# A change to a kernel

A Trainium2 kernel in Tile for eight cores. Each change is traced through the code before it is run; then its result is given, and at the end why.

## The inputs

From the reference program:

~~~python
kernel_name = 'mk_xattn_ffn_d2_seqx_r4_dc2b4e'
~~~

The reference program's inputs, by name, type and shape, before any split over the cores:

~~~text
x: bfloat16 [8, 256, 256]
ctx_1024: bfloat16 [8, 256, 256]
L0_xattn_Wq: bfloat16 [256, 256]
L0_xattn_bq: bfloat16 [256]
L0_xattn_Wk: bfloat16 [256, 256]
L0_xattn_bk: bfloat16 [256]
L0_xattn_Wv: bfloat16 [256, 256]
L0_xattn_bv: bfloat16 [256]
L0_xattn_Wo: bfloat16 [256, 256]
L0_xattn_bo: bfloat16 [256]
L0_ffn_router_weight: bfloat16 [8, 256]
L0_ffn_w1: bfloat16 [8, 512, 256]
L0_ffn_w2: bfloat16 [8, 256, 256]
L1_xattn_Wq: bfloat16 [256, 256]
L1_xattn_bq: bfloat16 [256]
L1_xattn_Wk: bfloat16 [256, 256]
L1_xattn_bk: bfloat16 [256]
L1_xattn_Wv: bfloat16 [256, 256]
L1_xattn_bv: bfloat16 [256]
L1_ffn_router_w: bfloat16 [8, 256]
L1_ffn_actor_w1: bfloat16 [50, 256]
L1_ffn_actor_b1: bfloat16 [50]
L1_ffn_actor_w2: bfloat16 [6, 50]
L1_ffn_actor_b2: bfloat16 [6]
L1_ffn_gate_w: bfloat16 [8, 672, 256]
L1_ffn_up_w: bfloat16 [8, 672, 256]
L1_ffn_down_w: bfloat16 [8, 256, 672]
~~~

## The kernel

This version passes the check below.

~~~python
import concourse.bass as bass
from concourse import mybir
from concourse.masks import make_identity
BF = mybir.dt.bfloat16
H16 = mybir.dt.float16
F = mybir.dt.float32
A = mybir.ActivationFunctionType
AX = mybir.AxisListType
OP = mybir.AluOpType
EPS = 1e-5
RG = [list(range(8))]
def input_shard_spec():
    b = ("core_a", "core_b", "hbm")
    return {"x": (b, None, None), "ctx_1024": (b, None, None)}
def kernel(tc, ins, outs):
    nc = tc.nc
    from contextlib import ExitStack
    with ExitStack() as es:
        cst = es.enter_context(tc.sbuf_pool(name="cst", bufs=1))
        class Stream:
            pass
        S = []
        for t in range(2):
            st = Stream()
            st.t = t
            st.wk = es.enter_context(tc.sbuf_pool(name=f"wk{t}", bufs=1))
            st.wk4 = es.enter_context(tc.sbuf_pool(name=f"wq{t}", bufs=4))
            st.wk8 = es.enter_context(tc.sbuf_pool(name=f"wr{t}", bufs=7))
            st.lg = es.enter_context(tc.psum_pool(name=f"plg{t}", bufs=1))
            S.append(st)
        U = [es.enter_context(tc.psum_pool(name=f"pun{i}", bufs=1)) for i in range(4)]
        tr = es.enter_context(tc.psum_pool(name="ptr", bufs=1))
        pfl = es.enter_context(tc.psum_pool(name="pfl", bufs=1))
        es.enter_context(tc.manual_schedule())
        busy = [None, None]
        used = [0, 0, 0, 0, 0]
        def bank(pool, name, dt=F, own2=False):
            if isinstance(pool, int):
                own = [0, 1] if pool == 0 else [2, 3]
                if busy[1 - pool] is None and not own2:
                    own = [0, 1, 2, 3]
                i = min(own, key=lambda j: used[j])
                used[4] += 1
                used[i] = used[4]
                pool = U[i]
            return pool.tile([128, 512 if dt == F else 1024], dt, tag="b", name=name)
        def full(name):
            ap = ins[name]
            return ap[tuple(slice(None) for _ in ap.shape)]
        def fl2(ap):
            return ap.rearrange("p a b -> p (a b)")
        W = {}
        P0, P1 = "L0_xattn_", "L1_xattn_"
        def mkw(key, eng):
            W[key] = cst.tile([128, 3, 256], BF, name=key)
            eng.memset(W[key][:, 2, :], 0.0)
        def loadw(key, bias, eng, eng2):
            t = W[key]
            eng.dma_start(out=t[:, 0:2, :], in_=full(key).rearrange("(k p) n -> p k n", p=128))
            eng2.dma_start(out=t[0:1, 2, :], in_=full(bias).unsqueeze(0))
        ident1 = cst.tile([128, 1], H16, name="ident1")
        nc.gpsimd.memset(ident1[:], 1.0)
        zer = cst.tile([128, 128], H16, name="zer")
        nc.vector.memset(zer[:], 1.0)
        flb = [None]
        def fill(n, cols=128):
            if flb[0] == "off":
                return
            if flb[0] is None:
                flb[0] = bank(pfl, "flb")
            for _ in range(n):
                nc.tensor.matmul(flb[0][:, 0:cols], zer[:], zer[:, 0:cols], start=True, stop=True, skip_group_check=True)
        ident = cst.tile([128, 128], H16, name="ident")
        make_identity(nc, ident[:])
        xb = cst.tile([128, 2, 256], BF, name="xb")
        ctxT = cst.tile([128, 2, 256], BF, name="ctxT")
        nc.sync.dma_start_transpose(out=ctxT[:], in_=full("ctx_1024").rearrange("o s h -> (o s) h"))
        nc.scalar.dma_start(out=xb[:], in_=full("x").rearrange("o (t p) h -> p (o t) h", p=128))
        VA = {}
        for l in range(2):
            S[l].qb = cst.tile([128, 4, 4, 128], H16, name=f"qb{l}")
            nc.vector.memset(S[l].qb[:].rearrange("p a b c -> p (a b c)"), 0.0)
            VA[l] = cst.tile([128, 2, 16, 17], H16, name=f"VA{l}")
            nc.gpsimd.memset(VA[l][:, :, :, 16:17], 1.0)
        for k in ("Wk", "Wq", "Wv", "Wo"):
            mkw(P0 + k, nc.gpsimd)
        loadw(P0 + "Wk", P0 + "bk", nc.scalar, nc.gpsimd)
        loadw(P0 + "Wq", P0 + "bq", nc.scalar, nc.gpsimd)
        loadw(P0 + "Wv", P0 + "bv", nc.sync, nc.gpsimd)
        loadw(P0 + "Wo", P0 + "bo", nc.sync, nc.gpsimd)
        ones = cst.tile([128, 256], BF, name="ones")
        mhalf = cst.tile([128, 1], F, name="mhalf")
        nc.vector.memset(mhalf[:], -0.5)
        QW, KW, KT = {}, {}, {}
        for l in range(2):
            KW[l] = cst.tile([128, 3, 16, 32], BF, name=f"WkP{l}")
            QW[l] = cst.tile([128, 3, 16, 32], BF, name=f"WqP{l}")
        nc.vector.memset(KW[0][:], 0.0)
        nc.vector.memset(QW[0][:], 0.0)
        nc.vector.memset(ones[:], 1.0)
        w1T, w2T, gT, uT, dT = [], [], [], [], []
        w1f = full("L0_ffn_w1").rearrange("e i h -> (e i) h")
        w2f = full("L0_ffn_w2").rearrange("e h i -> (e h) i")
        gf = full("L1_ffn_gate_w").rearrange("e i h -> (e i) h")
        uf = full("L1_ffn_up_w").rearrange("e i h -> (e i) h")
        df = full("L1_ffn_down_w").rearrange("e h i -> (e h) i")
        def ldT(lst, name, shape, src):
            t = cst.tile(shape, BF, name=f"{name}{len(lst)}")
            nc.sync.dma_start_transpose(out=t[:], in_=src)
            lst.append(t)
        for c in range(4):
            ldT(w1T, "w1T", [128, 2, 1024], w1f[c * 1024:(c + 1) * 1024, :])
            if c % 2 == 0:
                ldT(w2T, "w2T", [128, 2, 1024], w2f[c * 512:c * 512 + 1024, :])
        for c in range(4):
            ldT(gT, "gT", [128, 2, 1344], gf[c * 1344:(c + 1) * 1344, :])
            ldT(uT, "uT", [128, 2, 1344], uf[c * 1344:(c + 1) * 1344, :])
            ldT(dT, "dT", [128, 5, 512], df[c * 512:(c + 1) * 512, 0:640])
        def prep_pads(l, eng, nm):
            dst = (KW if nm == "k" else QW)[l]
            eng.tensor_copy(dst[:, :, :, 0:16], W[f"L{l}_xattn_W{nm}"][:].rearrange("p k (h d) -> p k h d", d=16))
            eng.memset(dst[0:1, 2, :, 16:17], 4.0 if nm == "k" else (-3.0, -4.0)[l])
        def kv_k(l, pool, gp, dve=False):
            if gp == 0:
                KT[l] = cst.tile([128, 4, 256], H16, name=f"KT{l}")
            pt = bank(pool, "kps")
            for gi in range(2):
                g = gp * 2 + gi
                for k in range(3):
                    nc.tensor.matmul(pt[:, gi * 256:(gi + 1) * 256], fl2(KW[l][:, k, 4 * g:4 * g + 4, :]), ctxT[:, k, :] if k < 2 else ones[:], start=(k == 0), stop=(k == 2))
                    if gi * 3 + k < 5:
                        yield
            o = fl2(KT[l][:, 2 * gp:2 * gp + 2, :])
            if dve:
                nc.vector.tensor_scalar(out=o, in0=pt[:], scalar1=0.25, scalar2=None, op0=OP.mult)
            else:
                nc.scalar.activation(o, pt[:], A.Copy, scale=0.25)
            yield
        def kv_v(l, pool):
            va = VA[l]
            pt = bank(pool, "vps")
            for kb in range(2):
                for k in range(3):
                    nc.tensor.matmul(pt[:, kb * 256:(kb + 1) * 256], ctxT[:, k, kb * 128:(kb + 1) * 128] if k < 2 else ones[:, 0:128], W[f"L{l}_xattn_Wv"][:, k, :], start=(k == 0), stop=(k == 2))
                    if kb * 3 + k < 5:
                        yield
            nc.vector.tensor_copy(va[:, :, :, 0:16], pt[:].rearrange("p (k h d) -> p k h d", k=2, d=16))
            yield
        def kv1():
            flb[0] = "off"
            yield from kv_k(1, pfl, 0, True)
            yield from kv_k(1, pfl, 1, True)
            yield from kv_v(1, pfl)
            flb[0] = None
            yield
            prep_router()
            yield
            while True:
                fill(2)
                yield
        tab = ["exp"]
        tiny = cst.tile([128, 1], F, name="tiny")
        def table(name):
            if tab[0] != name:
                nc.scalar.activation(tiny[:], mhalf[:], A.Exp if name == "exp" else A.Silu)
                tab[0] = name
        def evac(o, i, dve):
            if dve:
                nc.vector.tensor_copy(o, i)
            else:
                nc.scalar.activation(o, i, A.Copy)
        rcs = cst.tile([128, 2, 2, 16], F, name="rcs")
        flag = cst.tile([1, 1], mybir.dt.int32, name="flag")
        def safe():
            ok = cst.tile([128, 2, 2, 16], F, name="ok")
            okl = cst.tile([128, 2, 2, 16], F, name="okl")
            for l, lo, hi in ((0, 0.005, 6e4), (1, 0.005, 6e4)):
                nc.vector.tensor_scalar(out=okl[:, l], in0=rcs[:, l], scalar1=1 / hi, scalar2=None, op0=OP.is_gt)
                nc.vector.scalar_tensor_tensor(out=ok[:, l], in0=rcs[:, l], scalar=1 / lo, in1=okl[:, l], op0=OP.is_lt, op1=OP.mult)
            yield
            om = cst.tile([128, 1], F, name="om")
            nc.vector.tensor_reduce(out=om[:], in_=ok[:].rearrange("p a b c -> p (a b c)"), axis=AX.X, op=OP.min)
            omh = cst.tile([128, 1], H16, name="omh")
            nc.vector.tensor_copy(omh[:], om[:])
            yield
            flb[0] = "off"
            fp = bank(pfl, "flagps")
            nc.tensor.matmul(fp[0:1, 0:1], omh[:], ident1[:], start=True, stop=True)
            yield
            nc.vector.tensor_scalar(out=flag[:], in0=fp[0:1, 0:1], scalar1=-1.0, scalar2=128.0, op0=OP.mult, op1=OP.add)
            yield
        def g_max(l, s):
            nm = s.wk.tile([128, 16, 32], H16, name="nm")
            nc.vector.memset(nm[:], 0.0)
            q1 = s.wk.tile([128, 512], F, name="q1")
            nc.vector.tensor_copy(q1[:], s.qps[:])
            for h in range(16):
                sb = bank(s.t, "smax")
                nc.tensor.matmul(sb[:, 0:256], s.qb[:, h // 4, h % 4, :], KT[l][:, h // 4, :], start=True, stop=True)
                nc.vector.tensor_reduce(out=nm[:, h, 16:17], in_=sb[:, 0:256], axis=AX.X, op=OP.max, negate=True)
                yield 0.6
            pt = bank(tr, "nmT", H16)
            for g in range(4):
                nc.tensor.transpose(pt[:, g * 128:(g + 1) * 128], fl2(nm[:, 4 * g:4 * g + 4, :]), ident[:])
            nc.vector.tensor_tensor(out=q1[:], in0=q1[:], in1=pt[:, 0:512], op=OP.add)
            spread(s, q1, True)
            yield 0.6
        def g_ln(s, src, tag, dve=False, tb=None):
            wk = s.wk
            st = wk.tile([128, 6], F, name="st")
            mv = wk.tile([128, 2], F, name="mv")
            nc.vector.bn_stats(st[:], src)
            yield 0.45
            nc.vector.bn_aggr(mv[:], st[:])
            rstd = wk.tile([128, 1], F, name="rstd")
            nc.vector.tensor_scalar(out=mv[:, 1:2], in0=mv[:, 1:2], scalar1=EPS, scalar2=None, op0=OP.add)
            nc.gpsimd.tensor_tensor(out=rstd[:], in0=mv[:, 1:2], in1=mhalf[:], op=OP.pow)
            yield 0.95
            xn = wk.tile([128, 256], H16, name="xn")
            nc.vector.tensor_scalar(out=xn[:], in0=src, scalar1=mv[:, 0:1], scalar2=rstd[:], op0=OP.subtract, op1=OP.mult)
            yield 0.4
            pt = bank(tb or tr, "xTps", H16)
            for k in range(2):
                nc.tensor.transpose(pt[:, k * 128:(k + 1) * 128], xn[:, k * 128:(k + 1) * 128], ident[:])
            s.hT = wk.tile([128, 2, 128], H16, name="hT" + tag)
            evac(fl2(s.hT[:]), pt[:, 0:256], dve)
            yield 0.7
        def spread(s, ps, dve):
            for j in range(4):
                r = slice(32 * j, 32 * j + 32)
                evac(s.qb[r, :, j, :], ps[r, 0:512].rearrange("p (g t) -> p g t", t=128), j % 2 == 0 if dve is None else dve)
        def g_q(l, s, dve=None):
            qps = bank(tr, "qps")
            for g in range(4):
                for k in range(3):
                    nc.tensor.matmul(qps[:, g * 128:(g + 1) * 128], fl2(QW[l][:, k, 4 * g:4 * g + 4, :]), s.hT[:, k, :] if k < 2 else ones[:, 0:128], start=(k == 0), stop=(k == 2))
            s.qps = qps
            spread(s, qps, dve)
            yield 1.4
        def g_attn(l, s, ahead, side=None, npc=3):
            ops = s.ops = bank(s.lg, "ops")
            sbs = {}
            def scores(b):
                g, kb = b // 2, b % 2
                sb = sbs[b] = bank(s.t, "st", own2=(l == 1))
                nc.tensor.matmul(sb[:], KT[l][:, g, kb * 128:(kb + 1) * 128], s.qb[:, g, :, :].rearrange("p j t -> p (j t)"), start=True, stop=True)
            for b in range(ahead):
                scores(b)
            yield 0.4
            for b in range(8):
                g, kb = b // 2, b % 2
                E = s.wk4.tile([128, 4, 128], H16, name="E")
                nc.scalar.activation(fl2(E[:]), sbs[b][:], A.Exp)
                if b + ahead < 8:
                    scores(b + ahead)
                elif busy[1 - s.t] is None:
                    fill(4)
                if side is not None:
                    for _ in range(npc):
                        next(side, None)
                elif busy[1 - s.t] is None:
                    fill(2)
                for j in range(4):
                    h = 4 * g + j
                    nc.tensor.matmul(ops[:, h * 17:h * 17 + 17], E[:, j, :], VA[l][:, kb, h, :], start=(b == 0 and j == 0), stop=(kb == 1), skip_group_check=True)
                yield 0.5
        def g_norm(l, s, src, dve=False):
            wk = s.wk
            ov = s.ops[:, 0:272].rearrange("p (h d) -> p h d", d=17)
            rc = rcs[:, l, s.t, :]
            nc.vector.reciprocal(rc, ov[:, :, 16])
            yield 0.3
            rcb = rc.unsqueeze(2).to_broadcast([128, 16, 16])
            xo = wk.tile([128, 256], F, name=f"xo{l}")
            cx = wk.tile([128, 256], H16 if l == 0 else F, name=f"cx{l}")
            nc.vector.tensor_tensor(out=cx[:].rearrange("p (h d) -> p h d", d=16), in0=ov[:, :, 0:16], in1=rcb, op=OP.mult)
            if l == 0:
                yield 0.5
                pt = bank(tr, "cTps", H16)
                for k in range(2):
                    nc.tensor.transpose(pt[:, k * 128:(k + 1) * 128], cx[:, k * 128:(k + 1) * 128], ident[:])
                cT = wk.tile([128, 2, 128], H16, name="cT")
                evac(fl2(cT[:]), pt[:, 0:256], dve)
                yield 0.8
                po = bank(tr, "wops")
                for k in range(3):
                    nc.tensor.matmul(po[:, 0:256], cT[:, k, :] if k < 2 else ones[:, 0:128], W["L0_xattn_Wo"][:, k, :], start=(k == 0), stop=(k == 2))
                nc.vector.tensor_tensor(out=xo[:], in0=po[:, 0:256], in1=src, op=OP.add)
                yield 0.8
            else:
                nc.vector.tensor_tensor(out=xo[:], in0=cx[:], in1=src, op=OP.add)
                yield 0.8
            s.x = xo[:]
        rT, aT, dL = [], {}, []
        tri = cst.tile([128, 8, 8], F, name="tri")
        rwn = cst.tile([8, 2, 256], BF, name="rwn")
        aw1n = cst.tile([50, 256], BF, name="aw1n")
        aw2n = cst.tile([6, 50], BF, name="aw2n")
        dn = cst.tile([128, 2, 8, 32], BF, name="dn")
        identb = cst.tile([128, 128], BF, name="identb")
        b1z = cst.tile([128, 56], BF, name="b1z")
        def loads2():
            g = nc.gpsimd
            g.dma_start(out=rwn[:, 0, :], in_=full("L0_ffn_router_weight"))
            g.dma_start(out=rwn[:, 1, :], in_=full("L1_ffn_router_w"))
            g.dma_start(out=aw1n[:], in_=full("L1_ffn_actor_w1"))
            g.dma_start(out=aw2n[:], in_=full("L1_ffn_actor_w2"))
            for k in "kvq":
                mkw(P1 + "W" + k, g)
                loadw(P1 + "W" + k, P1 + "b" + k, g, g)
            g.memset(tri[:], 0.0)
            for e in range(1, 8):
                g.memset(tri[:, e, 0:e], 1.0)
            g.memset(KW[1][:], 0.0)
            prep_pads(1, g, "k")
            g.memset(QW[1][:], 0.0)
            g.memset(b1z[:], 0.0)
        def loads3():
            g = nc.gpsimd
            prep_pads(1, g, "q")
            for b in range(2):
                g.dma_start(out=dn[:, b], in_=df[:, 640:672].rearrange("(e b p) i -> b p e i", b=2, p=128)[b])
            g.dma_start(out=b1z[0:1, 0:50], in_=full("L1_ffn_actor_b1").unsqueeze(0))
            g.dma_start(out=b1z[0:1, 50:56], in_=full("L1_ffn_actor_b2").unsqueeze(0))
        def prep_router():
            pt = bank(tr, "rwps", BF)
            for l in range(2):
                for k in range(2):
                    nc.tensor.transpose(pt[:, (2 * l + k) * 8:(2 * l + k) * 8 + 8], rwn[:, l, k * 128:(k + 1) * 128], identb[0:8, 0:8])
            for k in range(2):
                nc.tensor.transpose(pt[:, 64 + 64 * k:64 + 64 * k + 50], aw1n[:, k * 128:(k + 1) * 128], identb[0:50, 0:50])
            nc.tensor.transpose(pt[0:50, 256:262], aw2n[:], identb[0:6, 0:6])
            r = cst.tile([128, 4, 8], BF, name="rT")
            nc.vector.tensor_copy(fl2(r[:]), pt[:, 0:32])
            rT.append(r)
            a1 = cst.tile([128, 2, 50], BF, name="a1T")
            nc.vector.tensor_copy(a1[:], pt[:, 64:192].rearrange("p (k a) -> p k a", k=2)[:, :, 0:50])
            a2 = cst.tile([50, 6], BF, name="a2T")
            nc.vector.tensor_scalar(out=a2[:], in0=pt[0:50, 256:262], scalar1=0.5, scalar2=None, op0=OP.mult)
            aT["1"], aT["2"] = a1, a2
        def prep_dl():
            pt = bank(tr, "dlps", BF)
            for gq in range(2):
                for b in range(2):
                    nc.tensor.transpose(pt[:, (gq * 2 + b) * 128:(gq * 2 + b) * 128 + 128], fl2(dn[:, b, 4 * gq:4 * gq + 4, :]), identb[:])
            d = cst.tile([128, 2, 256], BF, name="dL")
            nc.vector.tensor_copy(fl2(d[:]), pt[:, 0:512])
            dL.append(d)
        def bcast(s):
            sch = s.wk.tile([128, 8], H16, name="sch")
            nc.vector.tensor_copy(sch[:], s.sc[:])
            yield
            sb8 = s.wk.tile([128, 8, 128], H16, name="sb8")
            for hf in range(2):
                bp = bank(tr, "bps")
                for ei in range(4):
                    nc.tensor.matmul(bp[:, ei * 128:(ei + 1) * 128], sch[:, hf * 4 + ei:hf * 4 + ei + 1].to_broadcast([128, 128]), ident[:], start=True, stop=True)
                nc.scalar.activation(fl2(sb8[:, hf * 4:hf * 4 + 4, :]), bp[:], A.Copy)
                yield
            s.sb8 = sb8
            yield
        def g_router(l, s):
            wk, hT = s.wk, s.hT
            lp = bank(tr, "lps")
            for k in range(2):
                nc.tensor.matmul(lp[:, 0:8], hT[:, k, :], rT[0][:, 2 * l + k, :], start=(k == 0), stop=(k == 1))
            lg = wk.tile([128, 8], F, name="lg")
            nc.vector.tensor_copy(lg[:], lp[:, 0:8])
            yield
            if l == 1:
                ap = bank(tr, "aps")
                for k in range(2):
                    nc.tensor.matmul(ap[0:50, 0:128], aT["1"][:, k, :], hT[:, k, :], start=(k == 0), stop=False)
                nc.tensor.matmul(ap[0:50, 0:128], b1z[:, 0:50], ones[:, 0:128], start=False, stop=True)
            m8 = wk.tile([128, 1], F, name="m8")
            nc.vector.tensor_reduce(out=m8[:], in_=lg[:], axis=AX.X, op=OP.max)
            gt = wk.tile([128, 8, 8], F, name="gt")
            eq = wk.tile([128, 8, 8], F, name="eq")
            lj = lg[:].unsqueeze(1).to_broadcast([128, 8, 8])
            le = lg[:].unsqueeze(2).to_broadcast([128, 8, 8])
            nc.vector.tensor_tensor(out=eq[:], in0=lj, in1=le, op=OP.is_equal)
            nc.vector.tensor_tensor(out=gt[:], in0=lj, in1=le, op=OP.is_gt)
            nc.gpsimd.tensor_tensor(out=eq[:], in0=eq[:], in1=tri[:], op=OP.mult)
            nc.gpsimd.tensor_tensor(out=gt[:], in0=gt[:], in1=eq[:], op=OP.add)
            ld = wk.tile([128, 8], F, name="ld")
            nc.vector.tensor_scalar(out=ld[:], in0=lg[:], scalar1=m8[:], scalar2=None, op0=OP.subtract)
            yield
            th = wk.tile([128, 8], F, name="th")
            nc.scalar.activation(th[:], ld[:], A.Tanh, scale=0.5)
            if l == 1:
                ax = wk.tile([50, 128], F, name="ax")
                nc.vector.tensor_copy(ax[:], ap[0:50, 0:128])
                a2 = wk.tile([50, 128], F, name="a2")
                nc.gpsimd.tensor_tensor(out=a2[:], in0=ax[:], in1=ax[:], op=OP.mult)
                nc.gpsimd.tensor_scalar(out=a2[:], in0=a2[:], scalar1=0.044715, scalar2=1.0, op0=OP.mult, op1=OP.add)
                nc.gpsimd.tensor_tensor(out=a2[:], in0=a2[:], in1=ax[:], op=OP.mult)
            yield
            dd = wk.tile([128, 8], F, name="dd")
            rk = wk.tile([128, 8], F, name="rk")
            nc.vector.tensor_scalar(out=dd[:], in0=th[:], scalar1=-1.0, scalar2=1.0, op0=OP.mult, op1=OP.add)
            nc.vector.tensor_reduce(out=rk[:], in_=gt[:], axis=AX.X, op=OP.add)
            nc.vector.reciprocal(dd[:], dd[:])
            yield
            ex = wk.tile([128, 8], F, name="ex")
            nc.vector.scalar_tensor_tensor(out=ex[:], in0=th[:], scalar=1.0, in1=dd[:], op0=OP.add, op1=OP.mult)
            cb = wk.tile([128, 8], F, name="cb")
            sm = wk.tile([128, 1], F, name="sm")
            rsm = wk.tile([128, 1], F, name="rsm")
            sc = wk.tile([128, 8], F, name="sc")
            if l == 0:
                yield
                nc.vector.scalar_tensor_tensor(out=cb[:], in0=rk[:], scalar=1.5, in1=ex[:], op0=OP.is_lt, op1=OP.mult)
                yield
                nc.vector.tensor_reduce(out=sm[:], in_=cb[:], axis=AX.X, op=OP.add)
                nc.vector.reciprocal(rsm[:], sm[:])
                nc.vector.tensor_scalar(out=sc[:], in0=cb[:], scalar1=rsm[:], scalar2=None, op0=OP.mult)
                s.sc = sc
                yield from bcast(s)
                return
            nc.scalar.activation(a2[:], a2[:], A.Tanh, scale=0.7978845608028654)
            yield
            nc.vector.tensor_reduce(out=sm[:], in_=ex[:], axis=AX.X, op=OP.add)
            ag = wk.tile([50, 128], H16, name="ag")
            nc.vector.scalar_tensor_tensor(out=ag[:], in0=a2[:], scalar=1.0, in1=ax[:], op0=OP.add, op1=OP.mult)
            al = wk.tile([128, 8], F, name="al")
            nc.gpsimd.memset(al[:], -1e30)
            nc.vector.reciprocal(rsm[:], sm[:])
            yield
            ap = bank(tr, "alps")
            nc.tensor.matmul(ap[:, 0:6], ag[:], aT["2"][:], start=True, stop=False)
            nc.tensor.matmul(ap[:, 0:6], ones[:, 0:128], b1z[:, 50:56], start=False, stop=True)
            yield
            nc.vector.tensor_scalar(out=al[:, 0:6], in0=ap[:, 0:6], scalar1=-30.0, scalar2=30.0, op0=OP.max, op1=OP.min)
            yield
            mx = wk.tile([128, 8], F, name="mx")
            mi = wk.tile([128, 8], mybir.dt.uint32, name="mi")
            nc.vector.max(mx[:], al[:])
            nc.vector.max_index(mi[:], mx[:], al[:])
            yield
            kf = wk.tile([128, 1], F, name="kf")
            nc.vector.tensor_copy(kf[:], mi[:, 0:1])
            nc.vector.scalar_tensor_tensor(out=cb[:], in0=rk[:], scalar=kf[:], in1=ex[:], op0=OP.is_le, op1=OP.mult)
            nc.vector.tensor_scalar(out=sc[:], in0=cb[:], scalar1=rsm[:], scalar2=None, op0=OP.mult)
            s.sc = sc
            yield from bcast(s)
            scr = wk.tile([128, 8, 32], H16, name="scr")
            nc.gpsimd.tensor_copy(scr[:], sc[:].unsqueeze(2).to_broadcast([128, 8, 32]))
            yield
            yield
            bp = bank(tr, "bp")
            for gq in range(2):
                nc.tensor.matmul(bp[:, gq * 128:gq * 128 + 128], fl2(scr[:, 4 * gq:4 * gq + 4, :]), ident[:], start=True, stop=True)
            yield
            s.sbc = wk.tile([128, 256], H16, name="sbc")
            nc.scalar.activation(s.sbc[:], bp[:, 0:256], A.Copy)
        def mgu(l, e, b):
            if l == 0:
                c = (e % 2) * 512 + b * 128
                w = w1T[e // 2]
                return [w[:, k, c:c + 128] for k in range(2)], [w[:, k, c + 256:c + 384] for k in range(2)], w2T[e // 4][:, b, (e % 4) * 256:(e % 4) * 256 + 256]
            c, ei = e // 2, e % 2
            o = ei * 672 + b * 128
            return [gT[c][:, k, o:o + 128] for k in range(2)], [uT[c][:, k, o:o + 128] for k in range(2)], dT[c][:, b, ei * 256:ei * 256 + 256]
        def act(s_, ps, tanh):
            a = s_.wk8.tile([128, 256], H16, name="a")
            s = s_.wk4.tile([128, 256], H16, name="s")
            if not tanh:
                nc.scalar.activation(s[:], ps[:, 0:256], A.Silu)
                nc.vector.tensor_tensor(out=a[:], in0=s[:], in1=ps[:, 256:512], op=OP.mult)
            else:
                nc.scalar.activation(s[:], ps[:, 0:256], A.Tanh, scale=0.5)
                p = s_.wk4.tile([128, 256], H16, name="p")
                nc.vector.scalar_tensor_tensor(out=p[:], in0=s[:], scalar=1.0, in1=ps[:, 0:256], op0=OP.add, op1=OP.mult)
                nc.vector.scalar_tensor_tensor(out=a[:], in0=p[:], scalar=0.5, in1=ps[:, 256:512], op0=OP.mult, op1=OP.mult)
            return a
        def g_units(l, s, dst):
            hT, src = s.hT, s.x
            rg = g_router(l, s)
            next(rg)
            nbk = 2 if l == 0 else 5
            s.sc = s.sb8 = None
            blocks = [(e, b) for e in range(8) for b in range(nbk)]
            nu = len(blocks) // 2
            As, wss = {}, {}
            todo, pend = [], []
            y = []
            def scale(u):
                a, e0, e1 = As[u], blocks[2 * u][0], blocks[2 * u + 1][0]
                sb = s.sb8[:, e0:e0 + 1, :].to_broadcast([128, 2, 128]) if e0 == e1 else s.sb8[:, e0:e1 + 1, :]
                a2 = s.wk8.tile([128, 2, 128], H16, name="a2s")
                nc.gpsimd.tensor_tensor(out=a2[:], in0=a[:].rearrange("p (b t) -> p b t", b=2), in1=sb, op=OP.mult)
                As[u] = a2
            def down(u):
                if not y:
                    y.append(bank(s.lg, "y"))
                for ii in range(2):
                    nc.tensor.matmul(y[0][:, 0:256], As[u][:, ii, :], wss[u][ii][2], start=(u == 0 and ii == 0), stop=(l == 0 and u == nu - 1 and ii == 1))
            for u in range(nu):
                ps = bank(s.t, "gu")
                ws = wss[u] = [mgu(l, *blocks[2 * u + ii]) for ii in range(2)]
                for wi in range(2):
                    for ii in range(2):
                        c = wi * 256 + ii * 128
                        for k in range(2):
                            nc.tensor.matmul(ps[:, c:c + 128], ws[ii][wi][k], hT[:, k, :], start=(k == 0), stop=(k == 1))
                As[u] = act(s, ps, tab[0] == "exp")
                next(rg, None)
                for _ in range(2):
                    if pend and (len(pend) > 2 or len(todo) > 4):
                        down(pend.pop(0))
                if s.sb8 is not None:
                    for _ in range(2):
                        if len(todo) > 0:
                            scale(todo[0])
                            pend.append(todo.pop(0))
                todo.append(u)
                yield (0.8 if l == 0 else 0.7)
                if s.sb8 is None:
                    next(rg, None)
            for _ in rg:
                pass
            if l == 1:
                ps = bank(s.t, "gul")
                for gq in range(2):
                    for ei in range(4):
                        e = 4 * gq + ei
                        c, o = e // 2, (e % 2) * 672 + 640
                        r = slice(32 * ei, 32 * ei + 32)
                        for wi, w in enumerate((gT, uT)):
                            sl = slice(wi * 256 + gq * 128, wi * 256 + gq * 128 + 128)
                            for k in range(2):
                                nc.tensor.matmul(ps[r, sl], w[c][:, k, o:o + 32], hT[:, k, :], start=(k == 0), stop=(k == 1), tile_position=(0, 32 * ei), skip_group_check=True)
                a = act(s, ps, tab[0] == "exp")
            for u in todo:
                scale(u)
                pend.append(u)
            if l == 1:
                a2 = s.wk.tile([128, 256], H16, name="aL")
                nc.vector.tensor_tensor(out=a2[:], in0=a[:], in1=s.sbc[:], op=OP.mult)
            for u in pend:
                down(u)
            if l == 1:
                for gq in range(2):
                    nc.tensor.matmul(y[0][:, 0:256], a2[:, gq * 128:gq * 128 + 128], dL[0][:, gq, :], start=False, stop=(gq == 1))
            nc.vector.tensor_tensor(out=dst, in0=y[0][:, 0:256], in1=src, op=OP.add)
            s.x = dst
            yield 0.8
        mine = cst.tile([128, 2, 256], BF, name="mine")
        every = cst.tile([128, 8, 512], BF, name="every")
        def wide(s, g):
            busy[s.t] = "wide"
            yield from g
            busy[s.t] = None
        def chain(s, g):
            for d in g:
                if busy[1 - s.t] is None:
                    fill(int(NFC * d))
                yield d
        NFC = 10
        def seg(*gens):
            clk = [0.0] * len(gens)
            live = [True] * len(gens)
            while live[0]:
                i = min((i for i in range(len(gens)) if live[i]), key=lambda i: clk[i])
                try:
                    clk[i] += next(gens[i])
                except StopIteration:
                    live[i] = False
        def cat(*gens):
            for g in gens:
                yield from g() if callable(g) else g
        def slow(g):
            for _ in g:
                yield 1.5
        def do(f):
            def g():
                f()
                return
                yield
            return g
        A_, B_ = S
        fill(70)
        lnA, lnB = g_ln(A_, xb[:, 0, :], "a", True), g_ln(B_, xb[:, 1, :], "a", True, B_.lg)
        next(lnA)
        next(lnB)
        next(lnA)
        next(lnB)
        prep_pads(0, nc.vector, "k")
        next(lnA)
        for _ in kv_k(0, U[0], 0):
            pass
        next(lnA)
        prep_pads(0, nc.vector, "q")
        for _ in kv_k(0, U[1], 1):
            pass
        next(lnB)
        for _ in kv_v(0, U[2]):
            pass
        for _ in g_q(0, A_):
            pass
        loads2()
        next(lnB)
        nc.vector.tensor_copy(identb[:], ident[:])
        fill(8)
        def rest():
            for _ in range(2):
                yield
            prep_router()
        x2 = [s.wk.tile([128, 256], F, name="x2") for s in S]
        g = wide(A_, g_attn(0, A_, 3))
        next(g)
        for _ in g_q(0, B_, True):
            pass
        for _ in g:
            pass
        ca = cat(lambda: chain(A_, g_norm(0, A_, xb[:, 0, :], True)), lambda: chain(A_, g_ln(A_, A_.x, "m", True)))
        cb_ = wide(B_, g_attn(0, B_, 3, kv1()))
        seg(cb_, ca)
        table("silu")
        loads3()
        cb_ = cat(lambda: chain(B_, g_norm(0, B_, xb[:, 1, :])), lambda: chain(B_, g_ln(B_, B_.x, "m")))
        seg(ca, cb_)
        ua = wide(A_, g_units(0, A_, x2[0][:]))
        seg(ua, cb_)
        for _ in cb_:
            pass
        ca = cat(lambda: chain(A_, g_ln(A_, A_.x, "a")), do(lambda: table("exp")), lambda: chain(A_, g_q(1, A_)), lambda: wide(A_, g_attn(1, A_, 2)),
                 lambda: chain(A_, g_norm(1, A_, A_.x)), do(prep_dl), lambda: chain(A_, g_ln(A_, A_.x, "m")))
        ub = wide(B_, g_units(0, B_, x2[1][:]))
        seg(ub, ca)
        cb_ = cat(lambda: chain(B_, g_ln(B_, B_.x, "a")), lambda: chain(B_, g_q(1, B_)), lambda: wide(B_, g_attn(1, B_, 2)),
                  do(lambda: table("silu")), lambda: chain(B_, g_norm(1, B_, B_.x)), lambda: chain(B_, g_ln(B_, B_.x, "m")))
        seg(ca, cb_)
        ua = wide(A_, g_units(1, A_, mine[:, 0, :]))
        sf = safe()
        seg(cb_, ua)
        ub = wide(B_, g_units(1, B_, mine[:, 1, :]))
        seg(ub, ua, slow(sf))
        for _ in ua:
            pass
        fv = nc.values_load(flag[0:1, 0:1], min_val=0, max_val=128)
        with tc.If(fv > 0):
            busy[0] = busy[1] = "again"
            tab[0] = "exp"
            for s in S:
                s.x = xb[:, s.t, :]
                for l in range(2):
                    dst = x2[s.t][:] if l == 0 else mine[:, s.t, :]
                    for f in (lambda: g_ln(s, s.x, "a"), lambda: g_q(l, s), lambda: g_max(l, s), lambda: g_attn(l, s, 1),
                              lambda: g_norm(l, s, s.x), lambda: g_ln(s, s.x, "m"), lambda: g_units(l, s, dst)):
                        for _ in f():
                            pass
        mf = mine[:].rearrange("p t h -> p (t h)")
        with tc.collective(replica_groups=RG, shared_outs=[every[:]], sems=1) as cc:
            (recv,) = cc.sems
            inc = cc.remote_dma_broadcast_einops(every[:], mf, remote_sem=recv, repeat="R p f -> S p R f")
            cc.wait_inc(recv, inc, acquire=[every[:]])
        o = outs[0][:, :, :].rearrange("r (t p) h -> p r t h", p=128)
        ev = every[:].rearrange("p r (t h) -> p r t h", t=2)
        for t in range(2):
            (nc.sync if t == 0 else nc.scalar).dma_start(out=o[:, :, t, :], in_=ev[:, :, t, :])
~~~

## The check

Each version is built for the chip and then run in the instruction-level simulator with its race detector on. The run must end, and the outputs must be finite and agree with the reference within bounds. A version can fail by a data race, a semaphore race, a deadlock, NaN or inf, wrong values, a read of memory that it has not written, or a refusal by the build. The simulator fills memory that was never written with NaN and refuses most reads of bytes that still belong to an earlier tile. Tile gives a tile its slot at its first write; tiles of one tag take their slots in the order in which the code first writes them, while other ready work may be reordered; a deadlock over slots is found when the kernel is built. The race detector takes semaphore waits and drains, with what follows from them, as order. Queue order serves between TensorE's matmuls and transposes, except in the row-tile case below; on another engine it does not order a compute instruction's write after an earlier compute instruction's read, whatever the distance. It also counts as data races, when nothing orders them, two engines on one PSUM bank and 32-partition quadrant, reads included; two matmuls from different row tiles of one tiling mode into one bank and quadrant; and two Pool instructions in which different Q7 cores both read or both write the same 16 partitions, the cores being counted from each operand's start partition. A wait on an engine's compute instruction covers its earlier compute instructions. Most reads of SBUF or PSUM bytes last written under another tensor's name are refused, padding included.

## Change 1, to the kernel above

~~~diff
--- before.py
+++ after.py
@@ -148,16 +148,15 @@
             yield
         def kv1():
             flb[0] = "off"
-            yield from kv_k(1, pfl, 0, True)
-            yield from kv_k(1, pfl, 1, True)
+            for gp in range(2):
+                yield from kv_k(1, pfl, gp, True)
+                for _ in range(3):
+                    yield
             yield from kv_v(1, pfl)
             flb[0] = None
             yield
             prep_router()
             yield
-            while True:
-                fill(2)
-                yield
         tab = ["exp"]
         tiny = cst.tile([128, 1], F, name="tiny")
         def table(name):
@@ -196,7 +195,7 @@
             nc.vector.tensor_copy(q1[:], s.qps[:])
             for h in range(16):
                 sb = bank(s.t, "smax")
-                nc.tensor.matmul(sb[:, 0:256], s.qb[:, h // 4, h % 4, :], KT[l][:, h // 4, :], start=True, stop=True)
+                nc.tensor.matmul(sb[:, 0:256], s.qb[:, h % 4, h // 4, :], KT[l][:, h // 4, :], start=True, stop=True)
                 nc.vector.tensor_reduce(out=nm[:, h, 16:17], in_=sb[:, 0:256], axis=AX.X, op=OP.max, negate=True)
                 yield 0.6
             pt = bank(tr, "nmT", H16)
@@ -215,55 +214,68 @@
             rstd = wk.tile([128, 1], F, name="rstd")
             nc.vector.tensor_scalar(out=mv[:, 1:2], in0=mv[:, 1:2], scalar1=EPS, scalar2=None, op0=OP.add)
             nc.gpsimd.tensor_tensor(out=rstd[:], in0=mv[:, 1:2], in1=mhalf[:], op=OP.pow)
-            yield 0.95
+            yield 1.15
             xn = wk.tile([128, 256], H16, name="xn")
             nc.vector.tensor_scalar(out=xn[:], in0=src, scalar1=mv[:, 0:1], scalar2=rstd[:], op0=OP.subtract, op1=OP.mult)
-            yield 0.4
+            yield 0.45
             pt = bank(tb or tr, "xTps", H16)
             for k in range(2):
                 nc.tensor.transpose(pt[:, k * 128:(k + 1) * 128], xn[:, k * 128:(k + 1) * 128], ident[:])
+            yield 0.3
             s.hT = wk.tile([128, 2, 128], H16, name="hT" + tag)
             evac(fl2(s.hT[:]), pt[:, 0:256], dve)
-            yield 0.7
+            yield 0.4
         def spread(s, ps, dve):
             for j in range(4):
                 r = slice(32 * j, 32 * j + 32)
-                evac(s.qb[r, :, j, :], ps[r, 0:512].rearrange("p (g t) -> p g t", t=128), j % 2 == 0 if dve is None else dve)
+                evac(s.qb[r, j, :, :].rearrange("p g t -> p (g t)"), ps[r, 0:512], j % 2 == 0 if dve is None else dve)
         def g_q(l, s, dve=None):
             qps = bank(tr, "qps")
             for g in range(4):
                 for k in range(3):
                     nc.tensor.matmul(qps[:, g * 128:(g + 1) * 128], fl2(QW[l][:, k, 4 * g:4 * g + 4, :]), s.hT[:, k, :] if k < 2 else ones[:, 0:128], start=(k == 0), stop=(k == 2))
             s.qps = qps
+            yield 0.9
             spread(s, qps, dve)
-            yield 1.4
+            yield 1.3
         def g_attn(l, s, ahead, side=None, npc=3):
             ops = s.ops = bank(s.lg, "ops")
             sbs = {}
             def scores(b):
                 g, kb = b // 2, b % 2
                 sb = sbs[b] = bank(s.t, "st", own2=(l == 1))
-                nc.tensor.matmul(sb[:], KT[l][:, g, kb * 128:(kb + 1) * 128], s.qb[:, g, :, :].rearrange("p j t -> p (j t)"), start=True, stop=True)
+                nc.tensor.matmul(sb[:].rearrange("p (j t) -> p j t", j=4), KT[l][:, g, kb * 128:(kb + 1) * 128], s.qb[:, :, g, :], start=True, stop=True)
             for b in range(ahead):
                 scores(b)
             yield 0.4
+            Es = {}
+            def av(b):
+                g, kb = b // 2, b % 2
+                for j in range(4):
+                    h = 4 * g + j
+                    nc.tensor.matmul(ops[:, h * 17:h * 17 + 17], Es[b][:, j, :], VA[l][:, kb, h, :], start=(b == 0 and j == 0), stop=(kb == 1), skip_group_check=True)
             for b in range(8):
-                g, kb = b // 2, b % 2
-                E = s.wk4.tile([128, 4, 128], H16, name="E")
-                nc.scalar.activation(fl2(E[:]), sbs[b][:], A.Exp)
+                Es[b] = s.wk4.tile([128, 4, 128], H16, name="E")
+                nc.scalar.activation(fl2(Es[b][:]), sbs[b][:], A.Exp)
+                if b:
+                    av(b - 1)
                 if b + ahead < 8:
                     scores(b + ahead)
                 elif busy[1 - s.t] is None:
                     fill(4)
                 if side is not None:
                     for _ in range(npc):
-                        next(side, None)
+                        if next(side, "end") == "end":
+                            fill(1)
                 elif busy[1 - s.t] is None:
                     fill(2)
-                for j in range(4):
-                    h = 4 * g + j
-                    nc.tensor.matmul(ops[:, h * 17:h * 17 + 17], E[:, j, :], VA[l][:, kb, h, :], start=(b == 0 and j == 0), stop=(kb == 1), skip_group_check=True)
                 yield 0.5
+            for _ in side or ():
+                pass
+            if busy[1 - s.t] is None:
+                fill(6)
+            av(7)
+            yield 0.3
         def g_norm(l, s, src, dve=False):
             wk = s.wk
             ov = s.ops[:, 0:272].rearrange("p (h d) -> p h d", d=17)
@@ -279,14 +291,16 @@
                 pt = bank(tr, "cTps", H16)
                 for k in range(2):
                     nc.tensor.transpose(pt[:, k * 128:(k + 1) * 128], cx[:, k * 128:(k + 1) * 128], ident[:])
+                yield 0.3
                 cT = wk.tile([128, 2, 128], H16, name="cT")
                 evac(fl2(cT[:]), pt[:, 0:256], dve)
-                yield 0.8
+                yield 0.4
                 po = bank(tr, "wops")
                 for k in range(3):
                     nc.tensor.matmul(po[:, 0:256], cT[:, k, :] if k < 2 else ones[:, 0:128], W["L0_xattn_Wo"][:, k, :], start=(k == 0), stop=(k == 2))
+                yield 0.5
                 nc.vector.tensor_tensor(out=xo[:], in0=po[:, 0:256], in1=src, op=OP.add)
-                yield 0.8
+                yield 0.5
             else:
                 nc.vector.tensor_tensor(out=xo[:], in0=cx[:], in1=src, op=OP.add)
                 yield 0.8
@@ -461,14 +475,19 @@
             c, ei = e // 2, e % 2
             o = ei * 672 + b * 128
             return [gT[c][:, k, o:o + 128] for k in range(2)], [uT[c][:, k, o:o + 128] for k in range(2)], dT[c][:, b, ei * 256:ei * 256 + 256]
-        def act(s_, ps, tanh):
-            a = s_.wk8.tile([128, 256], H16, name="a")
+        def sig(s_, ps, tanh):
             s = s_.wk4.tile([128, 256], H16, name="s")
             if not tanh:
                 nc.scalar.activation(s[:], ps[:, 0:256], A.Silu)
+            else:
+                nc.scalar.activation(s[:], ps[:, 0:256], A.Tanh, scale=0.5)
+            return s, ps, tanh
+        def mul(s_, spt):
+            s, ps, tanh = spt
+            a = s_.wk8.tile([128, 256], H16, name="a")
+            if not tanh:
                 nc.vector.tensor_tensor(out=a[:], in0=s[:], in1=ps[:, 256:512], op=OP.mult)
             else:
-                nc.scalar.activation(s[:], ps[:, 0:256], A.Tanh, scale=0.5)
                 p = s_.wk4.tile([128, 256], H16, name="p")
                 nc.vector.scalar_tensor_tensor(out=p[:], in0=s[:], scalar=1.0, in1=ps[:, 0:256], op0=OP.add, op1=OP.mult)
                 nc.vector.scalar_tensor_tensor(out=a[:], in0=p[:], scalar=0.5, in1=ps[:, 256:512], op0=OP.mult, op1=OP.mult)
@@ -481,14 +500,14 @@
             s.sc = s.sb8 = None
             blocks = [(e, b) for e in range(8) for b in range(nbk)]
             nu = len(blocks) // 2
-            As, wss = {}, {}
+            As, wss, sg = {}, {}, {}
             todo, pend = [], []
             y = []
-            def scale(u):
+            def scale(u, eng=nc.gpsimd):
                 a, e0, e1 = As[u], blocks[2 * u][0], blocks[2 * u + 1][0]
                 sb = s.sb8[:, e0:e0 + 1, :].to_broadcast([128, 2, 128]) if e0 == e1 else s.sb8[:, e0:e1 + 1, :]
                 a2 = s.wk8.tile([128, 2, 128], H16, name="a2s")
-                nc.gpsimd.tensor_tensor(out=a2[:], in0=a[:].rearrange("p (b t) -> p b t", b=2), in1=sb, op=OP.mult)
+                eng.tensor_tensor(out=a2[:], in0=a[:].rearrange("p (b t) -> p b t", b=2), in1=sb, op=OP.mult)
                 As[u] = a2
             def down(u):
                 if not y:
@@ -503,7 +522,9 @@
                         c = wi * 256 + ii * 128
                         for k in range(2):
                             nc.tensor.matmul(ps[:, c:c + 128], ws[ii][wi][k], hT[:, k, :], start=(k == 0), stop=(k == 1))
-                As[u] = act(s, ps, tab[0] == "exp")
+                sg[u] = sig(s, ps, tab[0] == "exp")
+                if u:
+                    As[u - 1] = mul(s, sg[u - 1])
                 next(rg, None)
                 for _ in range(2):
                     if pend and (len(pend) > 2 or len(todo) > 4):
@@ -513,10 +534,13 @@
                         if len(todo) > 0:
                             scale(todo[0])
                             pend.append(todo.pop(0))
-                todo.append(u)
-                yield (0.8 if l == 0 else 0.7)
+                if u:
+                    todo.append(u - 1)
+                yield 0.65
                 if s.sb8 is None:
                     next(rg, None)
+            As[nu - 1] = mul(s, sg[nu - 1])
+            todo.append(nu - 1)
             for _ in rg:
                 pass
             if l == 1:
@@ -530,9 +554,9 @@
                             sl = slice(wi * 256 + gq * 128, wi * 256 + gq * 128 + 128)
                             for k in range(2):
                                 nc.tensor.matmul(ps[r, sl], w[c][:, k, o:o + 32], hT[:, k, :], start=(k == 0), stop=(k == 1), tile_position=(0, 32 * ei), skip_group_check=True)
-                a = act(s, ps, tab[0] == "exp")
+                a = mul(s, sig(s, ps, tab[0] == "exp"))
             for u in todo:
-                scale(u)
+                scale(u, nc.vector)
                 pend.append(u)
             if l == 1:
                 a2 = s.wk.tile([128, 256], H16, name="aL")
@@ -590,6 +614,7 @@
         for _ in kv_k(0, U[0], 0):
             pass
         next(lnA)
+        next(lnA)
         prep_pads(0, nc.vector, "q")
         for _ in kv_k(0, U[1], 1):
             pass
@@ -599,6 +624,7 @@
         for _ in g_q(0, A_):
             pass
         loads2()
+        next(lnB)
         next(lnB)
         nc.vector.tensor_copy(identb[:], ident[:])
         fill(8)
@@ -614,7 +640,7 @@
         for _ in g:
             pass
         ca = cat(lambda: chain(A_, g_norm(0, A_, xb[:, 0, :], True)), lambda: chain(A_, g_ln(A_, A_.x, "m", True)))
-        cb_ = wide(B_, g_attn(0, B_, 3, kv1()))
+        cb_ = wide(B_, g_attn(0, B_, 3, kv1(), 4))
         seg(cb_, ca)
         table("silu")
         loads3()
~~~

### Trace

1. Hunks in order.
- kv1: three bare yields after each kv_k; the endless `fill(2)` tail goes. Touches pfl.
- g_max, spread, scores: qb axes swap from [g, j] to [j, g].
- g_ln, g_q, g_norm: yields now stand between the PE write of a `tr` bank and its read.
- g_attn: av(b) moves one block later, the side generator is drained, a closing yield is added, and `fill(1)` runs when the side ends.
- act is split into sig and mul, with mul one unit late. The unit yield becomes 0.65, and the last scales go to VectorE.
- One more `next(lnA)` and `next(lnB)`; npc becomes 4.

2. Does the qb swap agree everywhere? spread writes `s.qb[r, j, :, :]` as 512 contiguous columns from `ps[r, 0:512]`, so column g*128+t lands at [j, g, t]. scores reads `s.qb[:, :, g, :]`, [128, 4, 128], into a (j t) view of one bank. g_max reads `[h % 4, h // 4]`. The qb memset covers the whole tile. All agree.

3. Start-up: g_ln now needs five nexts before hT is evacuated. lnA gets two, one, one and the new one, and evacuates before `g_q(0, A_)`. lnB also gets five before `g_q(0, B_, True)`, and its transposes go to `B_.lg`. Closed.

4. kv1: kv_k yields 6 times, plus 3, twice over: 18. kv_v adds 6, making 24. One more yield follows, then next number 26 runs prep_router. With four per block, that is block b=6. `next(side, "end")` returns None while the side lives, so `fill(1)` starts only after `flb[0] = None`. Closed.

5. The late mul: u0 in bank X, u1 in bank Y, `mul(u0)`, then u2 in X. With two own banks the read of X is issued before X is written again. At the borders, the 8-long rotations leave B's layer-0 u7 in bank 3, while A's layer-1 scores take banks 0 and 1. Slots of tag a: layer 1 holds at most six before scaling starts; wk8 has seven. Layer 0 ends with pend at five a2s tiles. Closed.

6. The `tr` pool has `bufs=1` and one tag "b". Question: with the new yields, can one stream write `tr` while the other stream's tile there still awaits its reader? seg has to be run by hand, smallest clock first.

7. First seg, B attention 0 against A norm: A transposes cTps at 0.8 and evacuates at 1.1; wops is written at 1.5 and read at 2.0. B's block 6, with prep_router, is at 3.4, while A's next step is at 4.1. A's xTps at 4.55 is left open when B stops at 4.7, but the next seg starts with A's evacuation, and loads3 touches no `tr`. Clear.

8. A units 0 against B norm: B's cTps is open from 0 to 0.3 and wops from 0.7 to 1.2. A's bps runs at 1.95 and 2.6. B's xTps is open from 3.75 to 4.05. Clear.

9. B units 0 against ca: A's xTps is open from 2.05 to 2.35 and qps from 2.75 to 3.65. B's bps is at 1.95 and 2.6. B's steps at 3.25 and later touch no `tr`. Clear. B stops at 8*0.65+0.8 = 6.0. A's attention started at 4.95, ran b0 at 5.35 and b1 at 5.85, and resumes at b2.

10. `seg(ca, cb_)`: A runs b2..b7 from 0 to 3.0, av(7) at 3.0, the reciprocal at 3.3, xo at 3.6, and prep_dl with bn_stats at 4.4. B's qps is open from 2.75 to 3.65, so prep_dl is clear of it. A then takes steps at 4.85, 6.0, 6.45 and 6.75, and stops at 7.15. B starts scores at 4.95 and runs b0 5.35, b1 5.85, b2 6.35, b3 6.85. B resumes at b4.

11. `seg(cb_, ua)`, B side: b4 0, b5 0.5, b6 1.0, b7 1.5, av(7) 2.0, reciprocal 2.3, xo 2.6, bn_stats 3.4, bn_aggr 3.85, xn 5.0, transposes into xTps at 5.45, evacuation at 5.75.

12. A side, g_router(1), two rg steps per unit until sb8 is set: u0 aps; at 0.65 ax; at 1.95 alps written and read; at 3.25 both bps halves; at 3.9 `s.sb8 = sb8`, then u6 builds scr. From there one step per unit: u7 at 4.55 passes the bare yield, and u8 at 5.2 issues `bp = bank(tr, "bp")` and its matmuls, then yields to 5.85. u9 at 5.85 issues `nc.scalar.activation(s.sbc[:], bp[:, 0:256], A.Copy)`.

13. So between 5.2 and 5.85 bp is open, and B runs at 5.45 and 5.75. Issue order:
- PE: bp matmuls, then B's xTps transposes.
- ScalarE: B's `evac(fl2(s.hT[:]), pt[:, 0:256], dve)`, then A's sbc copy. The call is `g_ln(B_, B_.x, "m")`, dve False, so evac is an activation.
The transposes need the only `tr` slot, which is freed after the sbc copy. The sbc copy stands behind the evac on ScalarE, which the Trainium skill's PSUM page calls strict FIFO. The evac needs the transposes. That is a cycle.

14. Did the old timing have it? With 0.7 per unit, bp was open from 5.6 to 6.3. B came in at b1, with bn_stats at 4.6, bn_aggr at 5.05, xn at 6.0 and transposes at 6.4, after the sbc copy at 6.3. The old code missed the overlap by 0.1. The new 0.65, the longer g_ln steps and the later attention shift it into the overlap.

15. Can reordering rescue it? The sbc copy is ready once bp is written, so a free scheduler could place it ahead of the evac. But `tc.manual_schedule()` is entered for the whole kernel, which points to program order per engine; its body is not shown, so this is the one doubt.

16. Later segs: B's units 1 run when A's rg has ended at u9, and safe uses pfl with fills off. The new VectorE scale is a plain SBUF tensor_tensor. The fallback branch runs generators one after another. No other fault.

17. Weighing: the only fault is the slot cycle on `tr` among bp, xTps, hT and sbc. It depends on program text, not on run timing, and would be met at the build. Values and bounds look sound otherwise. The forecast is a deadlock over slots.

Verdict before the run: it deadlocks (chance of passing: 13 in 100).

### Result

The version deadlocked.

~~~text
concourse.bass_interp.DeadlockException: Deadlock detected!
Tile xTps_1635 (needed by I-1636, InstMatmult from kernel.py::223) is waiting for a slot of tag 'b' of pool 'ptr' (bufs=1); all of that tag's slots are held by bp_1623.
If the tiles on a line above must be live at the same time, raise bufs= for their tag or give some of them another tag.
Core 0, ins I-1637, InstMatmult from kernel.py::223 deadlocked waiting for instruction I-1636, InstMatmult from kernel.py::223 to start in instruction I-1637
Core 0, ins I-1639, InstActivation from kernel.py::170 deadlocked waiting for instruction I-1636, InstMatmult from kernel.py::223 to complete in instruction I-1639
Core 0, ins I-1639, InstActivation from kernel.py::170 deadlocked waiting for instruction I-1637, InstMatmult from kernel.py::223 to complete in instruction I-1639
Core 0, ins I-1641, InstMatmult from kernel.py::524 deadlocked waiting for instruction I-1637, InstMatmult from kernel.py::223 to start in instruction I-1641
Core 0, ins I-1642, InstMatmult from kernel.py::524 deadlocked waiting for instruction I-1641, InstMatmult from kernel.py::524 to start in instruction I-1642
Core 0, ins I-1643, InstMatmult from kernel.py::524 deadlocked waiting for instruction I-1642, InstMatmult from kernel.py::524 to start in instruction I-1643
Core 0, ins I-1645, InstMatmult from kernel.py::524 deadlocked waiting for instruction I-1644, InstMatmult from /opt
~~~

## Trying a fix

Step 13 found it: xTps_1635, needed by I-1636, waits for the one slot of ptr, held by bp_1623. The sbc copy must precede another stream's turn; removing the yield before it ensures that and leaves the new timing intact.

~~~diff
--- before.py
+++ after.py
@@ -465,5 +465,4 @@
             for gq in range(2):
                 nc.tensor.matmul(bp[:, gq * 128:gq * 128 + 128], fl2(scr[:, 4 * gq:4 * gq + 4, :]), ident[:], start=True, stop=True)
-            yield
             s.sbc = wk.tile([128, 256], H16, name="sbc")
             nc.scalar.activation(s.sbc[:], bp[:, 0:256], A.Copy)
~~~

Both `bp` matmuls and the `sbc` copy now fall at 5.2, before stream B's transposes at 5.45. The router generator ends one unit earlier, but no clock of `seg` moves. `aps` stays open only from 0 to 0.65, while B touches no `tr` tile, and `alps` is read in the resume that writes it. No tile is added. The remaining risk is a later fault, such as a race or a wrong value, that the deadlock hid; recounts of banks and slots show none. Chance of passing: 88 in 100.

The patched version passed the check.

The run confirms the patch on the build and the simulator; it was not run on a chip. It cures the fault for the check: `bp` is written and read in one resume, so no stream comes between. It gives up the yield that let the `sbc` copy come a unit after its matmuls; the rest of the change stands. `aps` still stays open across a yield, and since the change so do `xTps`, `qps`, `cTps` and `wops`; clock values alone keep their `tr` tiles apart from those of the other stream.

## Why change 1 failed

The message and the code's `bufs=1` give the wait: the transposes into `xTps` (I-1636) need the one slot, which `bp` holds. That slot is freed only after the `sbc` copy, which the code issues on ScalarE behind the evacuation of `xTps` (I-1639), and the message shows that evacuation waiting for the transposes. Each waits for the next, so none can start while ScalarE's order stands. Before the change the `bp` line stood in `tr` as well. Clock values alone protected it: the copy came at 6.3 and the transposes at 6.4.

On a chip. The build stops while the instructions are being ordered, so no program exists and nothing reaches a chip.

The trace in hindsight. The forecast of a deadlock was right, by the right cause; steps 12 and 13 decided it. Step 15's doubt about `tc.manual_schedule()`, whose body is left out, is settled in effect: nothing moved the `sbc` copy ahead of the evacuation. The failing version stopped before its values and bounds could be tested. The patched version, which differs from it by one yield, passed the whole check, so the rest of the change showed no second fault there.

To carry over. When yields or their clock values change between generators that share a one-slot PSUM pool under manual scheduling, replay the clocks by hand and look for a stream that writes that pool between another stream's write and its reader. Such a write deadlocks when the reader stands, on an in-order queue, behind work that needs the waiting write. A margin such as 6.3 against 6.4 protects only that timing; between a write and its reader in one resume no other stream's write can come.
